# A change to a kernel

A Trainium2 kernel in raw Bass. Each change is traced through the code before it is run; then its result is given, and at the end why.

## The inputs

From the reference program:

~~~python
kernel_name = 'mk_vit_tower_cls_d1_tok_img768_r4_767b96'
~~~

The reference program's inputs, by name, type and shape:

~~~text
x: float32 [64, 64, 64, 3]
cls_tok: float32 [1, 1, 192]
L0_tok_W: float32 [768, 192]
L0_tok_b: float32 [192]
L0_tok_pos_emb: float32 [16, 192]
L0_attn_w_qkv: float32 [576, 192]
L0_attn_b_qkv: float32 [576]
L0_attn_w_out: float32 [192, 192]
L0_attn_b_out: float32 [192]
L0_ffn_weights_in: float32 [21, 192]
L0_ffn_weights_out: float32 [21, 192]
~~~

## The kernel

This version passes the check below. Parts that the changes do not touch are left out, as marked.

~~~python
import numpy as np
import concourse.bass as bass
from concourse import mybir
from contextlib import ExitStack
B, NP, D, PD = 64, 16, 192, 768
NT = NP + 1
H, HD = 12, 16
NODES = 21
NI = 10
LEAF = 15
FEAT = NODES + (NODES - 1 - NI) + (NODES - 1 - LEAF) + 1
P = 128
ST = 4
SB = B // ST
SC = SB * NT
KC = PD // P
C = D // 2
HC = H // 2
KR = NT * HC
TOK = SB * NP
QPAD = SC + 16
HA, HB = 8, 4
QH = 4
Q = H // QH
TILES = B * NP // P
ALLT = TILES + 1
FIRST = ((0, 1), (1, 2), (2, 4), (4, KC))
EPS = 1e-5
SCALING = HD ** -0.5
E = D + NODES
VW = C + HC
TF = 32
CUT = ((0, 107), (107, E - 107))
WARM = 8
CONSTS = 7
HB16 = SB // 2
def vit_block(nc, first_in, x_in, posb, w_qkv, w_out_in, bvo, cls_tok, w_node, small_in, out_patch, out_cls):
    fp32 = mybir.dt.float32
    ALU = mybir.AluOpType
    ACT = mybir.ActivationFunctionType
    AX = mybir.AxisListType
    v_scratch = nc.dram_tensor("v_scratch", (ST, P, 2 * D), fp32, kind="Internal").ap()
    vcls_scratch = nc.dram_tensor("vcls_scratch", (B, C), fp32, kind="Internal").ap()
    ctx = ExitStack()
    with ctx:
        def sb(name, shape):
            return ctx.enter_context(nc.sbuf_tensor(name, shape, fp32))
        def sem(name):
            return ctx.enter_context(nc.semaphore(name))
# ... lines 50 to 57 left out
        wn = sb("wn", [P, D])
# ... lines 59 to 68 left out
        h2x = sb("h2x", [P, ALLT, E])
        fin = sb("fin", [P, ALLT, D])
        hn = sb("hn", [P, 2, 2, D])
        hnc = sb("hnc", [B, D])
        stats = sb("stats", [P, 3, 6])
# ... lines 74 to 77 left out
        mv2 = sb("mv2", [P, ALLT, 2])
        ve2 = sb("ve2", [P, ALLT])
        rstd2 = sb("rstd2", [P, ALLT])
# ... lines 81 to 96 left out
        oT = sb("oT", [C + 1, 2, ST, 2, NP, HB16])
        oTc = sb("oTc", [C + 1, 2, B])
        lgs = sb("lgs", [P, ALLT, NODES])
        gel = sb("gel", [P, ALLT, TF])
        side = sb("side", [P, ALLT, NI, 2])
        path = sb("path", [P, ALLT, TF])
        ends = sb("ends", [P, ALLT])
        coef = sb("coef", [P, ALLT, TF])
        cT = sb("cT", [P, 3, P])
        warm_gelu = sb("warm_gelu", [P, 1])
        ps = ctx.enter_context(nc.psum_tensor("ps", [P, 8, 512], fp32))
        embedB = [ps[:, 3:5, 0:D], ps[:, 6:8, 0:D]] + [ps[:, b, 0:2 * D].rearrange("p (t d) -> p t d", t=2) for b in (5, 3)]
        idleB = ps[:, 2, 0:P]
        clsTB, meanB, woTB, trB = ps[:, 2], ps[:, 0], ps[:, 5], ps[:, 1]
        vclsB, w2B = ps[:, 1], ps[:, 5]
        valB = ps[:, 0, 0:2 * E].rearrange("p (t e) -> p t e", t=2)
        kaB, qaB, qbB = ps[:, 7], ps[:, 5], ps[:, 6]
# ... lines 114 to 121 left out
        treeB = [(2, 3, 4, 5), (0, 1), (6, 7, 2)]
# ... lines 123 to 129 left out
        out_done, pool_out_done = sem("out_done"), sem("pool_out_done")
# ... lines 131 to 134 left out
        pe_cT, pe_fin = sem("pe_cT"), sem("pe_fin")
        hcT_copied, hT_copied, woT_copied = sem("hcT_copied"), sem("hT_copied"), sem("woT_copied")
        kcls_copied, qk_copied, v_copied, lg_ready = sem("kcls_copied"), sem("qk_copied"), sem("v_copied"), sem("lg_ready")
        exp_done, pT_copied, oT_copied = sem("exp_done"), sem("pT_copied"), sem("oT_copied")
        gelu_done, cT_copied = sem("gelu_done"), sem("cT_copied")
        h_added, ve_ready, hn_ready, mask_ready = sem("h_added"), sem("ve_ready"), sem("hn_ready"), sem("mask_ready")
        winc_ready, w2_copied, vcls_copied, kda_ready = sem("winc_ready"), sem("w2_copied"), sem("vcls_copied"), sem("kda_ready")
        dif_ready, att_ready, h2_added, ve2_ready = sem("dif_ready"), sem("att_ready"), sem("h2_added"), sem("ve2_ready")
        scaled, path_ready, coef_ready, fin_ready, dve_step = sem("scaled"), sem("path_ready"), sem("coef_ready"), sem("fin_ready"), sem("dve_step")
        fin_copied = sem("fin_copied")
        consts_set, pool_consts, rstd_ready, std_ready, rstd2_ready = sem("consts_set"), sem("pool_consts"), sem("rstd_ready"), sem("std_ready"), sem("rstd2_ready")
        kdbc_ready, vd_zero, idle_set = sem("kdbc_ready"), sem("vd_zero"), sem("idle_set")
        pool_step = sem("pool_step")
        block = ctx.enter_context(nc.Block())
        def rows(t):
            return P if t < TILES else B
        def tokens(s):
            return TOK * s + B * min(s, 1)
        CLS = TOK
        def cls_places(ap):
            return ap.rearrange("p s (b n) -> p s b n", n=NT)[:, :, :, 0]
        def patch_places(ap):
            return ap.rearrange("p (t b n) -> p t b n", t=2, n=NT)[:, :, :, 1:]
        def by_image(ap):
            return ap.rearrange("p (t n b) -> p t b n", t=2, b=HB16)
        TREES = ((0, 4), (4, 2), (6, 3))
        def tree_path(eng, after, g, between=None):
            t0, nt = TREES[g]
            T = slice(t0, t0 + nt)
            src = h2x[:, T, D:D + NI]
            eng.tensor_scalar(side[:, T, :, 0], src, 0.0, None, ALU.is_le)
            after(eng.tensor_scalar(side[:, T, :, 1], src, 0.0, None, ALU.is_gt))
            eng.tensor_copy(path[:, T, 1:3], side[:, T, 0])
            def down(parents, a, n):
                return eng.tensor_tensor(path[:, T, 2 * a + 1:2 * (a + n) + 1].rearrange("p t (n e) -> p t n e", e=2),
                                         parents.unsqueeze(3).to_broadcast([P, nt, n, 2]),
                                         side[:, T, a:a + n], ALU.mult)
            after(down(side[:, T, 0], 1, 2))
            after(down(path[:, T, 3:7], 3, 4))
            if between is not None:
                between()
            if between is not None:
                eng.scalar_tensor_tensor(out=ends[:, T], in0=path[:, T, 7], scalar=6.0, in1=path[:, T, 8], op0=ALU.subtract, op1=ALU.add)
                after(down(path[:, T, 7:NI], 7, NI - 7))
                eng.tensor_copy(path[:, T, NODES:TF - 1], path[:, T, NI:NODES - 1])
                return eng.scalar_tensor_tensor(out=path[:, T, TF - 1], in0=path[:, T, NODES - 2], scalar=-1.0, in1=ends[:, T], op0=ALU.mult, op1=ALU.subtract)
            eng.tensor_tensor(ends[:, T], path[:, T, 7], path[:, T, 8], ALU.add)
            after(down(path[:, T, 7:NI], 7, NI - 7))
            eng.tensor_copy(path[:, T, NODES:TF - 1], path[:, T, NI:NODES - 1])
            after(eng.tensor_scalar(ends[:, T], ends[:, T], -1.0, 6.0, ALU.mult, ALU.add))
            return eng.tensor_tensor(path[:, T, TF - 1], ends[:, T], path[:, T, NODES - 2], ALU.subtract)
        def store_patches(eng, done, s, h):
            dst = out_patch[:, 2 * s + h].rearrange("(p t) d -> p t d", t=2)
            eng.dma_start(dst, fin[64 * h:64 * h + 64, 2 * s:2 * s + 2]).then_inc(done, 16)
        @block.sync
        def _(sp):
            def load_first(i):
                a, b = FIRST[i]
                sp.dma_start(first[:, a:b], first_in[:, a:b]).then_inc(in_first[i], 16)
            def store_values(s):
                sp.wait_ge(v_copied, s + 1)
                sp.dma_start(v_scratch[s], v_sb[:, s % 2].rearrange("p c t w -> p (c t w)")).then_inc(v_stored[s], 16)
            def load_values(s):
                sp.wait_ge(v_stored[s], 16)
                if s < 2:
                    sp.wait_ge(vd_zero, s + 1)
                else:
                    sp.wait_ge(pe_att, 2 * (s - 1))
                for n in range(HC):
                    src = v_scratch[s].rearrange("(n b) (g w) -> n (b g) w", b=HB16, w=C)[:, :, n * HD:(n + 1) * HD]
                    sp.dma_start(vd[NT * n + 1:NT * (n + 1), s % 2, :, n * HD:(n + 1) * HD], src).then_inc(v_back[s], 16)
            def store_cls_values():
                sp.wait_ge(vcls_copied, 1)
                sp.dma_start(vcls_scratch, vcls[:, 1]).then_inc(vcls_stored, 16)
            def spread_cls_values():
                sp.wait_ge(vcls_stored, 16)
                sp.wait_ge(vd_zero, 2)
                for n in range(HC):
                    dst = vd[NT * n:NT * n + 1, :, :, n * HD:(n + 1) * HD].rearrange("k i g d -> k (i g) d")
                    sp.dma_start(dst, vcls_scratch[:, n * HD:(n + 1) * HD].unsqueeze(0)).then_inc(vcls_spread, 16)
            load_first(0)
            load_first(2)
            sp.dma_start(x_sb[:, 0, 0:3], x_in[0, :, 0:3]).then_inc(in_x[1], 16)
            sp.dma_start(small[:], small_in).then_inc(in_small, 16)
            sp.dma_start(wox[0:C], w_out_in).then_inc(in_wox, 16)
            sp.dma_start(wox[C:C + 1, 1, 0:D], bvo[:, D:2 * D]).then_inc(in_wox, 16)
            sp.dma_start(wvx[0:C, :, 0:D], w_qkv[:, :, 2 * D:3 * D]).then_inc(in_wvx, 16)
            sp.dma_start(wvx[C:C + 1, 1, 0:D], bvo[:, 0:D]).then_inc(in_wvx, 16)
            sp.dma_start(wqk[0:C], w_qkv[:, :, 0:2 * D]).then_inc(in_wqk, 16)
            sp.dma_start(x_sb[:, 2], x_in[2]).then_inc(in_x[3], 16)
            for i in range(P // TF):
                sp.dma_start(wn[TF * i:TF * (i + 1)], w_node[0:TF]).then_inc(in_wnode, 16)
            store_cls_values()
            store_values(0)
            load_values(0)
            spread_cls_values()
            store_values(1)
            load_values(1)
            store_values(2)
            store_values(3)
            load_values(2)
            load_values(3)
            for s in range(ST):
                if s < 3:
                    sp.wait_ge(fin_copied, s + 1)
                else:
                    sp.wait_ge(fin_copied, 4)
                    sp.wait_ge(fin_ready, 1)
                store_patches(sp, out_done, s, 0)
                if s < 2:
                    store_patches(sp, out_done, s, 1)
            sp.wait_ge(out_done, 7 * 16)
            sp.wait_ge(pool_out_done, 2 * 16)
        @block.gpsimd
        def _(pool):
            def root(n, t0, nt, r):
                pool.wait_ge(ve_ready, n + 1)
                pool.tensor_tensor(rstd[0:r, t0:t0 + nt], ve[0:r, t0:t0 + nt], mhalf[0:r, 0:nt], ALU.pow).then_inc(rstd_ready, 1)
            def deviation(n, t0, nt, r):
                pool.wait_ge(rstd_ready, n + 1)
                pool.tensor_tensor(std[0:r, t0:t0 + nt], ve[0:r, t0:t0 + nt], rstd[0:r, t0:t0 + nt], ALU.mult).then_inc(std_ready, 1)
            def root2(s):
                pool.wait_ge(ve2_ready, s + 1)
                nt = 2 if s < ST - 1 else 3
                pool.tensor_tensor(rstd2[:, 2 * s:2 * s + nt], ve2[:, 2 * s:2 * s + nt], mhalf[:, 0:nt], ALU.pow).then_inc(rstd2_ready, 1)
            def spread_cls_key():
                pool.wait_ge(kcls_copied, 1)
                full = [64, ST, QH, SB]
                pool.tensor_tensor(kdb[:].rearrange("p s h (b n) -> p s h b n", n=NT)[:, :, :, :, 0],
                                   kclsb[:].unsqueeze(2).unsqueeze(3).to_broadcast(full),
                                   mask[0:64, 0:QH].unsqueeze(1).unsqueeze(3).to_broadcast(full), ALU.mult).then_inc(kdbc_ready, 1)
            steps = [0]
            def after(ins):
                steps[0] += 1
                ins.then_inc(pool_step, 1)
                pool.wait_ge(pool_step, steps[0])
            def path_of(g):
                pool.wait_ge(h2_added, (2, 3)[g])
                tree_path(pool, after, g).then_inc(path_ready, 1)
            pool.memset(mhalf[:], -0.5).then_inc(pool_consts, 1)
            pool.memset(qa[:, :, SC:], 0.0).then_inc(pool_consts, 1)
            pool.memset(qb[:, :, SC:], 0.0).then_inc(pool_consts, 1)
            pool.memset(path[:, :, 0:1], 0.0).then_inc(pool_consts, 1)
            pool.memset(gel[:, :, 0:1], 0.0).then_inc(pool_consts, 1)
            pool.wait_ge(pool_consts, 5)
            root(0, 0, 2, P)
            deviation(0, 0, 2, P)
            root(1, TILES, 1, B)
            deviation(1, TILES, 1, B)
            root(2, 2, 2, P)
            deviation(2, 2, 2, P)
            root(3, 4, 2, P)
            deviation(3, 4, 2, P)
            pool.wait_ge(in_small, 16)
            spread_cls_key()
            root(4, 6, 2, P)
            deviation(4, 6, 2, P)
            root2(0)
            path_of(0)
            root2(1)
            path_of(1)
            root2(2)
            root2(3)
            pool.wait_ge(fin_copied, 3)
            store_patches(pool, pool_out_done, 2, 1)
            pool.wait_ge(fin_ready, 2)
            pool.dma_start(out_cls, fin[0:B, TILES]).then_inc(pool_out_done, 16)
        @block.scalar
        def _(sc):
            def load_first(i):
                a, b = FIRST[i]
                sc.dma_start(first[:, a:b], first_in[:, a:b]).then_inc(in_first[i], 16)
            def clear_values(i):
                sc.wait_ge(idle_set, 1)
                sc.activation(vd[:, i, :, 0:C], idle[0:KR, 0:C].unsqueeze(1).to_broadcast([KR, 2 * SB, C]), ACT.Copy).then_inc(vd_zero, 1)
            def copy_hcT():
                sc.wait_ge(pe_hcT, 1)
                sc.activation(hnT[0:C, :, CLS:CLS + B], clsTB[0:C, 0:2 * B].rearrange("p (c q) -> p c q", c=2), ACT.Copy).then_inc(hcT_copied, 1)
            def copy_woT():
                sc.wait_ge(pe_woT, 1)
                sc.activation(woT[:], woTB[0:C, 0:2 * (D + 1)].rearrange("p (c e) -> p c e", c=2), ACT.Copy).then_inc(woT_copied, 1)
            def copy_hT(s):
                sc.wait_ge(pe_hT, s + 1)
                sc.activation(hnT[0:C, :, tokens(s):tokens(s) + TOK], trB[0:C].rearrange("p (c q) -> p c q", c=2), ACT.Copy).then_inc(hT_copied, 1)
            def copy_cls_key():
                sc.wait_ge(pe_q, 1)
                sc.wait_ge(in_small, 16)
                sc.activation(kclsb[:], qbB[64:P, CLS:CLS + 1], ACT.Copy).then_inc(kcls_copied, 1)
            def copy_keys(s):
                sc.wait_ge(pe_q, s + 1)
                for n in range(QH):
                    sc.activation(patch_places(kdb[:, s, n]), by_image(qbB[64:P, 0:TOK]), ACT.Copy, scale=mask[0:64, n:n + 1])
            def copy_queries(s):
                if s == 0:
                    sc.wait_ge(pool_consts, 5)
                    sc.activation(cls_places(qb[:, :, 0:SC]), qbB[0:64, CLS:CLS + 1].unsqueeze(2).to_broadcast([64, ST, SB]), ACT.Copy, scale=SCALING)
                    sc.activation(cls_places(qa[:, :, 0:SC]), qaB[:, CLS:CLS + 1].unsqueeze(2).to_broadcast([P, ST, SB]), ACT.Copy, scale=SCALING)
                sc.activation(patch_places(qb[:, s, 0:SC]), by_image(qbB[0:64, 0:TOK]), ACT.Copy, scale=SCALING)
                sc.activation(patch_places(qa[:, s, 0:SC]), by_image(qaB[:, 0:TOK]), ACT.Copy, scale=SCALING).then_inc(qk_copied, 1)
            def exps(s, i):
                sc.wait_ge(dif_ready, s + 1)
# ... lines 336 to 340 left out
            def copy_pT(s, i):
                sc.wait_ge(pe_pT, 2 * s + i + 1)
                if s:
                    sc.wait_ge(pe_att, 2 * (s - 1) + i + 1)
                sc.activation(pT[:, i], pTB[i][0:KR].rearrange("p (g q) -> p g q", g=4), ACT.Copy).then_inc(pT_copied, 1)
            def copy_oT(s, i):
                sc.wait_ge(pe_oT, 2 * s + i + 1)
                src = oTB[i][0:C].rearrange("p (c b q) -> p c b q", c=2, q=32)
                sc.activation(oT[0:C, :, s, i].rearrange("p c n b -> p c b n"), src[:, :, :, 1:NT], ACT.Copy)
                sc.activation(oTc[0:C, :, s * SB + i:(s + 1) * SB:2], src[:, :, :, 0], ACT.Copy).then_inc(oT_copied, 1)
            def gelus(g):
                t0, nt = TREES[g]
                sc.wait_ge(scaled, g + 1)
                parents = lgs[:, t0:t0 + nt, 0:NI].unsqueeze(3).to_broadcast([P, nt, NI, 2])
                sc.activation(gel[:, t0:t0 + nt, 1:NODES].rearrange("p t (n e) -> p t n e", e=2), parents, ACT.Gelu)
                sc.activation(gel[:, t0:t0 + nt, NODES:TF], lgs[:, t0:t0 + nt, NI:NODES], ACT.Gelu).then_inc(gelu_done, 1)
            def copy_cT(g):
                sc.wait_ge(pe_cT, g + 1)
                r = TF * TREES[g][1]
                sc.activation(cT[0:r, g], coefB[g][0:r], ACT.Copy).then_inc(cT_copied, 1)
            def copy_fin(b, pair):
                sc.wait_ge(pe_fin, 2 if pair == 2 else 1)
                sc.activation(fin[:, 2 * pair:2 * pair + 2], ps[:, b:b + 2, 0:D], ACT.Copy).then_inc(fin_copied, 1)
            def copy_fin_last():
                sc.wait_ge(pe_fin, 3)
                sc.activation(fin[:, 7], ps[:, 7, 0:D], ACT.Copy).then_inc(fin_copied, 1)
            load_first(1)
            load_first(3)
            sc.dma_start(pos[0:64], posb[0:P:2]).then_inc(in_pos, 16)
            sc.dma_start(pos[64:P, 1:3], posb[0:P:2, 1:3]).then_inc(in_pos, 16)
            sc.dma_start(x_sb[:, 0, 3:KC], x_in[0, :, 3:KC]).then_inc(in_x1b, 16)
            sc.dma_start(hx[0:B, TILES, 0:D], cls_tok.to_broadcast([B, D])).then_inc(in_cls, 16)
            sc.dma_start(x_sb[:, 1], x_in[1]).then_inc(in_x[2], 16)
            for j, (a, n) in enumerate(((0, P), (P, P), (2 * P, D - P), (P + D, D - P))):
                sc.dma_start(wqk[C:C + 1, 1, a:a + n].unsqueeze(2), small_in[0:n, P + j:P + j + 1].unsqueeze(0), allow_slow_non_contiguous=True).then_inc(in_bqk, 16)
            clear_values(0)
            clear_values(1)
# ... lines 378 to 410 left out
            copy_pT(3, 0)
            sc.activation(warm_gelu[:], mask[:, 0:1], ACT.Gelu)
            copy_pT(3, 1)
            copy_oT(2, 0)
            copy_oT(2, 1)
            copy_oT(3, 0)
            gelus(0)
            copy_oT(3, 1)
            copy_cT(0)
            gelus(1)
            copy_fin(2, 0)
            gelus(2)
            copy_cT(1)
            copy_fin(4, 1)
            copy_cT(2)
            copy_fin(0, 2)
            copy_fin_last()
            sc.wait_ge(fin_copied, 4)
            sc.wait_ge(fin_ready, 1)
            store_patches(sc, out_done, 3, 1)
        @block.vector
        def _(dve):
            steps = [0]
            def after(ins):
                steps[0] += 1
                ins.then_inc(dve_step, 1)
                dve.wait_ge(dve_step, steps[0])
            def sums(src, tiles, i0=0):
                for i, t in enumerate(tiles):
                    last = dve.bn_stats(stats[0:rows(t), i0 + i], src[0:rows(t), t, 0:D])
                return last
            def spreads(tiles, mv_, ve_, ve_sem):
                for i, t in enumerate(tiles):
                    last = dve.bn_aggr(mv_[0:rows(t), t], stats[0:rows(t), i])
                after(last)
                rr = rows(tiles[0])
                T = slice(tiles[0], tiles[-1] + 1)
                dve.tensor_scalar(ve_[0:rr, T], mv_[0:rr, T, 1], EPS, None, ALU.add).then_inc(ve_sem, 1)
            def cls_statistics():
                dve.wait_ge(in_cls, 16)
                after(sums(hx, (TILES,)))
                spreads((TILES,), mv, ve, ve_ready)
            def cls_norm():
                dve.wait_ge(rstd_ready, 2)
                dve.tensor_scalar(hnc[:], hx[0:B, TILES, 0:D], mv[0:B, TILES, 0:1], rstd[0:B, TILES:ALLT], ALU.subtract, ALU.mult).then_inc(hn_ready, 1)
            def masks():
                dve.wait_ge(in_small, 16)
                dve.tensor_tensor(mask4[:], mask[:, 0:QH], mask[:, QH:HA], ALU.add)
                dve.tensor_reduce(out=halfof[:], in_=ident[0:B, 0:B].rearrange("p (x c t) -> p c x t", c=2, t=2), axis=AX.XY, op=ALU.add)
            def position_bias():
                dve.wait_ge(in_pos, 32)
                dve.tensor_tensor(posbias[0:64], pos[0:64, 0], pos[0:64, 2], ALU.add)
                after(dve.tensor_tensor(posbias[64:P], pos[64:P, 1], pos[64:P, 2], ALU.add))
            def head_masks():
                after(dve.tensor_reduce(out=headof[:], in_=ident[0:KR, 0:KR].rearrange("p (h k) -> p h k", k=NT), axis=AX.X, op=ALU.add))
                dve.tensor_copy(vd[:, :, :, C:VW].rearrange("p i g h -> p (i g) h"),
                                headof[:].unsqueeze(1).to_broadcast([KR, 4 * SB, HC])).then_inc(mask_ready, 1)
            def add_pos(s):
                dve.wait_ge(pe_h, s + 1)
                dve.tensor_tensor(hx[:, 2 * s:2 * s + 2, 0:D], embedB[s], posbias[:].unsqueeze(1).to_broadcast([P, 2, D]), ALU.add).then_inc(h_added, 1)
            def statistics(s):
                dve.wait_ge(h_added, s + 1)
                after(sums(hx, (2 * s, 2 * s + 1)))
                spreads((2 * s, 2 * s + 1), mv, ve, ve_ready)
            def norm(s):
                dve.wait_ge(rstd_ready, s + 2 if s else 1)
                if s >= 2:
                    dve.wait_ge(pe_hT, s - 1)
                for t in range(2):
                    n = 2 * s + t
                    last = dve.tensor_scalar(hn[:, s % 2, t], hx[:, n, 0:D], mv[:, n, 0:1], rstd[:, n:n + 1], ALU.subtract, ALU.mult)
                last.then_inc(hn_ready, 1)
            def center_weights():
                dve.wait_ge(pe_mean, 1)
                dve.wait_ge(in_wox, 32)
                dve.tensor_tensor(wvx[0:C, :, D:E], wox[0:C, :, D:E], meanB[0:C, 0:NODES].unsqueeze(1).to_broadcast([C, 2, NODES]),
                                  ALU.subtract).then_inc(winc_ready, 1)
            def copy_w2():
                dve.wait_ge(pe_w2, 1)
                dve.tensor_copy(wox[0:C, 0, D:E], w2B[0:C, 0:NODES])
                dve.tensor_copy(wox[0:C + 1, 1, D:E], w2B[0:C + 1, NODES:2 * NODES]).then_inc(w2_copied, 1)
            def copy_vcls():
                dve.wait_ge(pe_vcls, 1)
                dve.wait_ge(std_ready, 2)
                after(dve.tensor_scalar(vcls[:, 0], vclsB[0:B, 0:C], halfof[:, 0:1], None, ALU.mult))
                dve.scalar_tensor_tensor(out=vcls[:, 1], in0=vclsB[64:P, 0:C], scalar=halfof[:, 1:2], in1=vcls[:, 0], op0=ALU.mult, op1=ALU.add)
                dve.tensor_scalar(hx[0:B, TILES, D:E], vclsB[64:P, C:C + NODES], std[0:B, TILES:ALLT], None, ALU.mult).then_inc(vcls_copied, 1)
            def copy_values(s):
                dve.wait_ge(pe_v, s + 1)
                if s >= 2:
                    dve.wait_ge(v_stored[s - 2], 16)
                dve.tensor_copy(v_sb[:, s % 2], valB[:, :, 0:D].rearrange("p t (c w) -> p c t w", c=2)).then_inc(v_copied, 1)
            def scale_own_logits(s):
                dve.wait_ge(std_ready, s + 2 if s else 1)
                T = slice(2 * s, 2 * s + 2)
                dve.tensor_tensor(hx[:, T, D:E], valB[:, :, D:E], std[:, T].unsqueeze(2).to_broadcast([P, 2, NODES]), ALU.mult).then_inc(lg_ready, 1)
            def spread_cls_key():
                dve.wait_ge(pe_ka, 1)
                full = [P, ST, QH, SB]
                dve.tensor_tensor(kda[:].rearrange("p s h (b n) -> p s h b n", n=NT)[:, :, :, :, 0],
                                  kaB[:, CLS:CLS + 1].unsqueeze(2).unsqueeze(3).to_broadcast(full),
                                  mask4[:].unsqueeze(1).unsqueeze(3).to_broadcast(full), ALU.mult)
# ... lines 513 to 520 left out
            def row_maxima(s):
                dve.wait_ge(pe_sc, s + 1)
                scores = scB.rearrange("p q (h k) -> p q h k", k=NT)
                after(dve.tensor_reduce(out=smax[:].rearrange("p (q h) -> p q h", q=Q), in_=scores, axis=AX.X, op=ALU.max))
# ... lines 525 to 530 left out
            def normalise(s, i):
                dve.wait_ge(pe_att, 2 * s + i + 1)
                after(dve.reciprocal(rinv[:, i].rearrange("p (g h) -> p g h", h=HC), attB[i][:, :, C:VW]))
                if s:
                    dve.wait_ge(pe_oT, 2 * (s - 1) + i + 1)
                dve.tensor_tensor(att[:, i].rearrange("p g (c h d) -> p (g c) h d", c=2, d=HD),
                                  attB[i][:, :, 0:C].rearrange("p g (h d) -> p g h d", d=HD),
                                  rinv[:, i].rearrange("p (g h) -> p g h", h=HC).unsqueeze(3).to_broadcast([P, 4, HC, HD]),
                                  ALU.mult).then_inc(att_ready, 1)
            def residual(s):
                dve.wait_ge(pe_o, s + 1)
                dve.tensor_tensor(h2x[:, 2 * s:2 * s + 2], outB, hx[:, 2 * s:2 * s + 2], ALU.add).then_inc(h2_added, 1)
            def residual_last(t):
                dve.wait_ge(pe_o, ST + t)
                dve.tensor_tensor(h2x[:, 6 + t], lastB[t], hx[:, 6 + t], ALU.add).then_inc(h2_added, 1)
            def cls_residual():
                dve.wait_ge(pe_oc, 1)
                for u, (a, n) in enumerate(CUT):
                    last = dve.tensor_tensor(h2x[0:B, TILES, a:a + n], clsoB[64 * u:64 * u + 64, 0:n], hx[0:B, TILES, a:a + n], ALU.add)
                last.then_inc(h2_added, 1)
            def statistics2(s):
                dve.wait_ge(h2_added, s + 1)
                after(sums(h2x, (2 * s, 2 * s + 1)))
                spreads((2 * s, 2 * s + 1), mv2, ve2, ve2_ready)
            def sums_last(i):
                dve.wait_ge(h2_added, ST + i)
                return sums(h2x, (6 + i,), i)
            def scale_logits(g):
                t0, nt = TREES[g]
                dve.wait_ge(rstd2_ready, (2, 3, 4)[g])
                dve.tensor_tensor(lgs[:, t0:t0 + nt], h2x[:, t0:t0 + nt, D:E], rstd2[:, t0:t0 + nt].unsqueeze(2).to_broadcast([P, nt, NODES]),
                                  ALU.mult).then_inc(scaled, 1)
            def coefficients(g):
                t0, nt = TREES[g]
                dve.wait_ge(gelu_done, g + 1)
                if g < 2:
                    dve.wait_ge(path_ready, g + 1)
                dve.tensor_tensor(coef[:, t0:t0 + nt], gel[:, t0:t0 + nt], path[:, t0:t0 + nt], ALU.mult).then_inc(coef_ready, 1)
            def finish_last():
                dve.wait_ge(pe_fin, 3)
                dve.tensor_tensor(fin[:, 6], ps[:, 6, 0:D], h2x[:, 6, 0:D], ALU.add).then_inc(fin_ready, 1)
                dve.tensor_tensor(fin[0:B, TILES], ps[0:B, 2, 0:D], h2x[0:B, TILES, 0:D], ALU.add).then_inc(fin_ready, 1)
            dve.memset(idle[:], 0.0).then_inc(idle_set, 1)
            dve.memset(hnT[C:C + 1, 1], 1.0).then_inc(consts_set, 1)
            dve.memset(oT[C:C + 1, 1], 1.0).then_inc(consts_set, 1)
            dve.memset(oTc[C:C + 1, 1], 1.0).then_inc(consts_set, 1)
            dve.memset(wvx[C:C + 1, 1, D:E], 0.0).then_inc(consts_set, 1)
            dve.memset(mv2[B:P, TILES], 1.0).then_inc(consts_set, 1)
            dve.memset(h2x[B:P, TILES, D:E], 0.0).then_inc(consts_set, 1)
            dve.memset(meanw[:], 1.0 / D).then_inc(consts_set, 1)
            dve.wait_ge(consts_set, CONSTS)
# ... lines 582 to 627 left out
            statistics2(0)
            normalise(2, 0)
            residual(1)
            normalise(2, 1)
            statistics2(1)
            normalise(3, 0)
            scale_logits(0)
            normalise(3, 1)
            coefficients(0)
            residual(2)
            statistics2(2)
            residual_last(0)
            sums_last(0)
            residual_last(1)
            sums_last(1)
            cls_residual()
            after(sums_last(2))
            spreads((6, 7, TILES), mv2, ve2, ve2_ready)
            scale_logits(1)
            def other_groups():
                coefficients(1)
                scale_logits(2)
            after(tree_path(dve, after, 2, other_groups))
            coefficients(2)
            finish_last()
        @block.tensor
        def _(pe):
            def idle_matmuls(n, bank=idleB):
                for _ in range(n):
                    pe.matmul(bank, idle[:], idle[:], start=True, stop=True)
# ... lines 658 to 681 left out
            def turn_cls():
                pe.wait_ge(hn_ready, 2)
                for c in range(2):
                    last = pe.transpose(clsTB[0:C, c * B:(c + 1) * B], hnc[:, c * C:(c + 1) * C], ident[0:B, 0:B])
                last.then_inc(pe_hcT, 1)
# ... lines 687 to 735 left out
            def project_tokens(s, dst, col):
                n = TOK if s else TOK + 1
                for c in range(2):
                    last = pe.matmul(dst[:, 0:n], wqk[0:C + c, c, col * P:(col + 1) * P], hnT[0:C + c, c, tokens(s):tokens(s) + n], start=(c == 0), stop=(c == 1))
                return last
# ... lines 741 to 773 left out
            def turn_probs(s, i):
                pe.wait_ge(exp_done, 2 * s + i + 1)
                if (s, i) == (1, 0):
                    pe.wait_ge(qk_copied, ST)
                elif s:
                    pe.wait_ge(pT_copied, 2 * s + i - 1)
                if s >= 2 and i:
                    pe.wait_ge(oT_copied, 2 * (s - 1))
                for g in range(4):
                    last = pe.transpose(pTB[i][0:KR, g * P:(g + 1) * P], ex[:, i, g], ident[:])
                last.then_inc(pe_pT, 1)
            def attend(s, i):
                pe.wait_ge(pT_copied, 2 * s + i + 1)
                if i == 0:
# ... lines 788 to 799 left out
                                             start=True, stop=True)
                last.then_inc(pe_att, 1)
            def turn_outputs(s, i):
                pe.wait_ge(att_ready, 2 * s + i + 1)
                if i:
                    pe.wait_ge(pT_copied, (4, 6, 8, 8)[s])
                elif s == 0:
                    pe.wait_ge(w2_copied, 1)
                else:
                    pe.wait_ge(oT_copied, 2 * s - 1)
                for c in range(2):
                    for g in range(2):
                        last = pe.transpose(oTB[i][0:C, (2 * c + g) * P:(2 * c + g + 1) * P], att[:, i, g, c * C:(c + 1) * C], ident[:])
                last.then_inc(pe_oT, 1)
            def out_tile(dst, s, t):
                for c in range(2):
                    last = pe.matmul(dst, oT[0:C + c, c, s, t].rearrange("p n b -> p (n b)"), wox[0:C + c, c], start=(c == 0), stop=(c == 1))
                return last
            def project_out(s):
                pe.wait_ge(oT_copied, 2 * (s + 1))
                if s == 0:
                    pe.wait_ge(dif_ready, ST)
                else:
                    pe.wait_ge(h2_added, s)
                out_tile(outB[:, 0], s, 0)
                out_tile(outB[:, 1], s, 1).then_inc(pe_o, 1)
            def project_last(t):
                pe.wait_ge(oT_copied, 2 * (ST - 1) + t + 1)
                out_tile(lastB[t], ST - 1, t).then_inc(pe_o, 1)
            def project_cls():
                pe.wait_ge(oT_copied, 2 * ST)
                pe.wait_ge(h2_added, ST)
                for c in range(2):
                    for u, (a, n) in enumerate(CUT):
                        last = pe.matmul(clsoB[64 * u:64 * u + 64, 0:n], oTc[0:C + c, c], wox[0:C + c, c, a:a + n], start=(c == 0), stop=(c == 1))
                last.then_inc(pe_oc, 1)
            def turn_coef(g):
                t0, nt = TREES[g]
                pe.wait_ge(coef_ready, g + 1)
                if g == 2:
                    pe.wait_ge(fin_copied, 1)
                pe.transpose(coefB[g][0:TF * nt], coef[:, t0:t0 + nt].rearrange("p t f -> p (t f)"), ident[:]).then_inc(pe_cT, 1)
            def carry(t, bank, added):
                pe.wait_ge(h2_added, added)
                if t == 7:
                    pe.wait_ge(cT_copied, 1)
                pe.matmul(ps[:, bank, 0:D], ident[:], h2x[:, t, 0:D], start=True, stop=False)
            def tree_out(g):
                t0, nt = TREES[g]
                pe.wait_ge(cT_copied, g + 1)
                if g == 0:
                    pe.wait_ge(in_wnode, 64)
                for i in range(nt):
                    fresh = t0 + i in (6, TILES)
                    last = pe.matmul(ps[:, treeB[g][i], 0:D], cT[TF * i:TF * (i + 1), g], wn[TF * i:TF * (i + 1)], start=fresh, stop=True)
                last.then_inc(pe_fin, 1)
            pe.wait_ge(idle_set, 1)
            idle_matmuls(WARM)
            project_first()
            project_second()
            turn_wout()
# ... lines 861 to 911 left out
            project_out(2)
            turn_outputs(3, 1)
            project_last(0)
            turn_coef(0)
            project_last(1)
            project_cls()
            carry(0, 2, ST + 1)
            carry(1, 3, ST + 1)
            carry(2, 4, ST + 1)
            carry(3, 5, ST + 2)
            tree_out(0)
            carry(4, 0, ST + 2)
            turn_coef(1)
            carry(5, 1, ST + 2)
            carry(7, 7, ST + 2)
            turn_coef(2)
            tree_out(1)
            tree_out(2)
def kernel(**inputs):
    import numpy as _np
    import concourse.bacc as _bacc
    from concourse import mybir as _mybir
    from concourse.bass_utils import run_bass_kernel_spmd as _run
    a = {k: _np.asarray(v) for k, v in inputs.items()}
    xt = a["x"].reshape(ST, SB, 4, 16, 4, 16, 3).transpose(3, 5, 6, 0, 2, 4, 1).reshape(KC, P, ST, SB * NP)
    xt = _np.ascontiguousarray(xt.transpose(2, 1, 0, 3))
    w_tok = a["L0_tok_W"].reshape(KC, P, D).transpose(1, 0, 2)
    first = _np.concatenate([w_tok, xt[0]], 2)
    pos = _np.repeat(a["L0_tok_pos_emb"], SB, 0).reshape(2, P, D)
    posb = _np.stack([pos[0], pos[1], _np.tile(a["L0_tok_b"], (P, 1))], 1)
    wq, wk, wv = _np.split(a["L0_attn_w_qkv"], 3)
    bq, bk, bv = _np.split(a["L0_attn_b_qkv"], 3)
    w = _np.concatenate([wq[:P], wk[:P], wq[P:], wk[P:], wv])
    w_qkv = w.T.reshape(2, C, 3 * D).transpose(1, 0, 2)
    last64 = [_np.concatenate([b[P:], b[P:]]) for b in (bq, bk)]
    b_qkv = _np.stack([bq[:P], bk[:P], last64[0], last64[1]], 1)
    w_out = a["L0_attn_w_out"].T.reshape(2, C, D).transpose(1, 0, 2)
    w_in = a["L0_ffn_weights_in"].T.reshape(2, C, NODES).transpose(1, 0, 2)
    w_node = a["L0_ffn_weights_out"][_np.minimum(_np.arange(FEAT), NODES - 1)]
    masks = _np.zeros((P, HA + HC), _np.float32)
    masks[_np.arange(P), _np.arange(P) // HD] = 1.0
    masks[_np.arange(P), HA + _np.arange(P) % HC] = 1.0
    small = _np.concatenate([_np.eye(P, dtype=_np.float32), b_qkv, masks], 1)
    arrays = {
        "first_in": first, "x_in": xt[1:], "posb": posb, "w_qkv": w_qkv, "w_out_in": _np.concatenate([w_out, w_in], 2),
        "bvo": _np.concatenate([bv, a["L0_attn_b_out"]]).reshape(1, 2 * D), "cls_tok": a["cls_tok"].reshape(1, D),
        "w_node": w_node, "small_in": small,
    }
    arrays = {k: _np.ascontiguousarray(v) for k, v in arrays.items()}
    nc = _bacc.Bacc("TRN2", target_bir_lowering=False, num_devices=1)
    f32 = _mybir.dt.float32
    args = {k: nc.dram_tensor(k, v.shape, f32, kind="ExternalInput").ap() for k, v in arrays.items()}
    out_patch = nc.dram_tensor("out_patch", (P, TILES, D), f32, kind="ExternalOutput").ap()
    out_cls = nc.dram_tensor("out_cls", (B, D), f32, kind="ExternalOutput").ap()
    vit_block(nc, out_patch=out_patch, out_cls=out_cls, **args)
    r = _run(nc, [arrays], core_ids=[0])
    patch, cls = r.results[0]["out_patch"], r.results[0]["out_cls"]
    patch = patch.reshape(8, SB, ST, 2, D).transpose(2, 1, 3, 0, 4).reshape(B, NP, D)
    return _np.concatenate([cls[:, None, :], patch], 1)
~~~

## The check

Each version is built for the chip and then run in the instruction-level simulator with its race detector on. The run must end, and the outputs must be finite and agree with the reference within bounds. A version can fail by a data race, a semaphore race, a deadlock, NaN or inf, wrong values, a read of memory that it has not written, or a refusal by the build. The simulator fills memory that was never written with NaN and refuses most reads of bytes that still belong to an earlier tile.

## Change 1, to the kernel above

~~~diff
--- before.py
+++ after.py
@@ -104,6 +104,8 @@
         coef = sb("coef", [P, ALLT, TF])
         cT = sb("cT", [P, 3, P])
         warm_gelu = sb("warm_gelu", [P, 1])
+        spread_out = sb("spread_out", [P, D])
+        moments = sb("moments", [P, 3])
         ps = ctx.enter_context(nc.psum_tensor("ps", [P, 8, 512], fp32))
         embedB = [ps[:, 3:5, 0:D], ps[:, 6:8, 0:D]] + [ps[:, b, 0:2 * D].rearrange("p (t d) -> p t d", t=2) for b in (5, 3)]
         idleB = ps[:, 2, 0:P]
@@ -141,7 +143,7 @@
         winc_ready, w2_copied, vcls_copied, kda_ready = sem("winc_ready"), sem("w2_copied"), sem("vcls_copied"), sem("kda_ready")
         dif_ready, att_ready, h2_added, ve2_ready = sem("dif_ready"), sem("att_ready"), sem("h2_added"), sem("ve2_ready")
         scaled, path_ready, coef_ready, fin_ready, dve_step = sem("scaled"), sem("path_ready"), sem("coef_ready"), sem("fin_ready"), sem("dve_step")
-        fin_copied = sem("fin_copied")
+        fin_copied, act_step, act_spread, oTc_copied = sem("fin_copied"), sem("act_step"), sem("act_spread"), sem("oTc_copied")
         consts_set, pool_consts, rstd_ready, std_ready, rstd2_ready = sem("consts_set"), sem("pool_consts"), sem("rstd_ready"), sem("std_ready"), sem("rstd2_ready")
         kdbc_ready, vd_zero, idle_set = sem("kdbc_ready"), sem("vd_zero"), sem("idle_set")
         pool_step = sem("pool_step")
@@ -234,15 +236,17 @@
             store_values(3)
             load_values(2)
             load_values(3)
-            for s in range(ST):
-                if s < 3:
-                    sp.wait_ge(fin_copied, s + 1)
-                else:
-                    sp.wait_ge(fin_copied, 4)
-                    sp.wait_ge(fin_ready, 1)
-                store_patches(sp, out_done, s, 0)
-                if s < 2:
-                    store_patches(sp, out_done, s, 1)
+            sp.wait_ge(fin_copied, 1)
+            store_patches(sp, out_done, 0, 0)
+            store_patches(sp, out_done, 0, 1)
+            sp.wait_ge(fin_copied, 2)
+            store_patches(sp, out_done, 1, 0)
+            sp.wait_ge(fin_copied, 3)
+            store_patches(sp, out_done, 2, 0)
+            sp.wait_ge(fin_copied, 4)
+            sp.wait_ge(fin_ready, 2)
+            store_patches(sp, out_done, 3, 0)
+            sp.dma_start(out_cls, fin[0:B, TILES]).then_inc(out_done, 16)
             sp.wait_ge(out_done, 7 * 16)
             sp.wait_ge(pool_out_done, 2 * 16)
         @block.gpsimd
@@ -255,6 +259,8 @@
                 pool.tensor_tensor(std[0:r, t0:t0 + nt], ve[0:r, t0:t0 + nt], rstd[0:r, t0:t0 + nt], ALU.mult).then_inc(std_ready, 1)
             def root2(s):
                 pool.wait_ge(ve2_ready, s + 1)
+                if s == 2:
+                    pool.wait_ge(act_spread, 1)
                 nt = 2 if s < ST - 1 else 3
                 pool.tensor_tensor(rstd2[:, 2 * s:2 * s + nt], ve2[:, 2 * s:2 * s + nt], mhalf[:, 0:nt], ALU.pow).then_inc(rstd2_ready, 1)
             def spread_cls_key():
@@ -275,8 +281,9 @@
             pool.memset(qa[:, :, SC:], 0.0).then_inc(pool_consts, 1)
             pool.memset(qb[:, :, SC:], 0.0).then_inc(pool_consts, 1)
             pool.memset(path[:, :, 0:1], 0.0).then_inc(pool_consts, 1)
-            pool.memset(gel[:, :, 0:1], 0.0).then_inc(pool_consts, 1)
-            pool.wait_ge(pool_consts, 5)
+            pool.memset(gel[:, 0:TREES[1][0], 0:1], 0.0).then_inc(pool_consts, 1)
+            pool.memset(coef[:, TREES[1][0]:, 0:1], 0.0).then_inc(pool_consts, 1)
+            pool.wait_ge(pool_consts, 6)
             root(0, 0, 2, P)
             deviation(0, 0, 2, P)
             root(1, TILES, 1, B)
@@ -295,10 +302,10 @@
             path_of(1)
             root2(2)
             root2(3)
+            pool.wait_ge(fin_copied, 2)
+            store_patches(pool, pool_out_done, 1, 1)
             pool.wait_ge(fin_copied, 3)
             store_patches(pool, pool_out_done, 2, 1)
-            pool.wait_ge(fin_ready, 2)
-            pool.dma_start(out_cls, fin[0:B, TILES]).then_inc(pool_out_done, 16)
         @block.scalar
         def _(sc):
             def load_first(i):
@@ -326,7 +333,7 @@
                     sc.activation(patch_places(kdb[:, s, n]), by_image(qbB[64:P, 0:TOK]), ACT.Copy, scale=mask[0:64, n:n + 1])
             def copy_queries(s):
                 if s == 0:
-                    sc.wait_ge(pool_consts, 5)
+                    sc.wait_ge(pool_consts, 6)
                     sc.activation(cls_places(qb[:, :, 0:SC]), qbB[0:64, CLS:CLS + 1].unsqueeze(2).to_broadcast([64, ST, SB]), ACT.Copy, scale=SCALING)
                     sc.activation(cls_places(qa[:, :, 0:SC]), qaB[:, CLS:CLS + 1].unsqueeze(2).to_broadcast([P, ST, SB]), ACT.Copy, scale=SCALING)
                 sc.activation(patch_places(qb[:, s, 0:SC]), by_image(qbB[0:64, 0:TOK]), ACT.Copy, scale=SCALING)
@@ -346,23 +353,40 @@
             def copy_oT(s, i):
                 sc.wait_ge(pe_oT, 2 * s + i + 1)
                 src = oTB[i][0:C].rearrange("p (c b q) -> p c b q", c=2, q=32)
-                sc.activation(oT[0:C, :, s, i].rearrange("p c n b -> p c b n"), src[:, :, :, 1:NT], ACT.Copy)
-                sc.activation(oTc[0:C, :, s * SB + i:(s + 1) * SB:2], src[:, :, :, 0], ACT.Copy).then_inc(oT_copied, 1)
-            def gelus(g):
-                t0, nt = TREES[g]
-                sc.wait_ge(scaled, g + 1)
+                sc.activation(oT[0:C, :, s, i].rearrange("p c n b -> p c b n"), src[:, :, :, 1:NT], ACT.Copy).then_inc(oT_copied, 1)
+                sc.activation(oTc[0:C, :, s * SB + i:(s + 1) * SB:2], src[:, :, :, 0], ACT.Copy).then_inc(oTc_copied, 1)
+            def variance():
+                t = 5
+                total, minus_mean, squares = [moments[:, j:j + 1] for j in range(3)]
+                sc.wait_ge(h2_added, 3)
+                sc.activation(spread_out[:], h2x[:, t, 0:D], ACT.Copy, accum_out=total).then_inc(act_step, 1)
+                sc.wait_ge(act_step, 1)
+                sc.activation(minus_mean, total, ACT.Copy, scale=-1.0 / D).then_inc(act_step, 1)
+                sc.wait_ge(act_step, 2)
+                sc.activation(spread_out[:], h2x[:, t, 0:D], ACT.Square, bias=minus_mean, accum_out=squares).then_inc(act_step, 1)
+                sc.wait_ge(act_step, 3)
+                sc.activation(ve2[:, t:t + 1], squares, ACT.Copy, scale=1.0 / D, bias=EPS).then_inc(act_spread, 1)
+            def gelus_first():
+                t0, nt = TREES[0]
+                sc.wait_ge(scaled, 1)
                 parents = lgs[:, t0:t0 + nt, 0:NI].unsqueeze(3).to_broadcast([P, nt, NI, 2])
                 sc.activation(gel[:, t0:t0 + nt, 1:NODES].rearrange("p t (n e) -> p t n e", e=2), parents, ACT.Gelu)
                 sc.activation(gel[:, t0:t0 + nt, NODES:TF], lgs[:, t0:t0 + nt, NI:NODES], ACT.Gelu).then_inc(gelu_done, 1)
+            def gelus(g):
+                t0, nt = TREES[g]
+                sc.wait_ge(rstd2_ready, g + 2)
+                for t in range(t0, t0 + nt):
+                    last = sc.activation(gel[:, t, 0:NODES], h2x[:, t, D:E], ACT.Gelu, scale=rstd2[:, t:t + 1])
+                last.then_inc(gelu_done, 1)
             def copy_cT(g):
                 sc.wait_ge(pe_cT, g + 1)
                 r = TF * TREES[g][1]
                 sc.activation(cT[0:r, g], coefB[g][0:r], ACT.Copy).then_inc(cT_copied, 1)
             def copy_fin(b, pair):
-                sc.wait_ge(pe_fin, 2 if pair == 2 else 1)
+                sc.wait_ge(pe_fin, pair + 1)
                 sc.activation(fin[:, 2 * pair:2 * pair + 2], ps[:, b:b + 2, 0:D], ACT.Copy).then_inc(fin_copied, 1)
             def copy_fin_last():
-                sc.wait_ge(pe_fin, 3)
+                sc.wait_ge(pe_fin, 4)
                 sc.activation(fin[:, 7], ps[:, 7, 0:D], ACT.Copy).then_inc(fin_copied, 1)
             load_first(1)
             load_first(3)
@@ -414,19 +438,20 @@
             copy_oT(2, 0)
             copy_oT(2, 1)
             copy_oT(3, 0)
-            gelus(0)
+            gelus_first()
             copy_oT(3, 1)
+            variance()
             copy_cT(0)
+            copy_fin(2, 0)
             gelus(1)
-            copy_fin(2, 0)
             gelus(2)
+            copy_fin(4, 1)
             copy_cT(1)
-            copy_fin(4, 1)
             copy_cT(2)
             copy_fin(0, 2)
             copy_fin_last()
             sc.wait_ge(fin_copied, 4)
-            sc.wait_ge(fin_ready, 1)
+            sc.wait_ge(fin_ready, 2)
             store_patches(sc, out_done, 3, 1)
         @block.vector
         def _(dve):
@@ -435,6 +460,10 @@
                 steps[0] += 1
                 ins.then_inc(dve_step, 1)
                 dve.wait_ge(dve_step, steps[0])
+            def mark(ins):
+                steps[0] += 1
+                ins.then_inc(dve_step, 1)
+                return steps[0]
             def sums(src, tiles, i0=0):
                 for i, t in enumerate(tiles):
                     last = dve.bn_stats(stats[0:rows(t), i0 + i], src[0:rows(t), t, 0:D])
@@ -549,25 +578,40 @@
                     last = dve.tensor_tensor(h2x[0:B, TILES, a:a + n], clsoB[64 * u:64 * u + 64, 0:n], hx[0:B, TILES, a:a + n], ALU.add)
                 last.then_inc(h2_added, 1)
             def statistics2(s):
+                tiles = (2 * s, 2 * s + 1) if s < 2 else (2 * s,)
                 dve.wait_ge(h2_added, s + 1)
-                after(sums(h2x, (2 * s, 2 * s + 1)))
-                spreads((2 * s, 2 * s + 1), mv2, ve2, ve2_ready)
+                after(sums(h2x, tiles))
+                spreads(tiles, mv2, ve2, ve2_ready)
             def sums_last(i):
                 dve.wait_ge(h2_added, ST + i)
-                return sums(h2x, (6 + i,), i)
-            def scale_logits(g):
-                t0, nt = TREES[g]
-                dve.wait_ge(rstd2_ready, (2, 3, 4)[g])
+                return mark(sums(h2x, (6 + i,), i))
+            def aggregate_last(i, summed):
+                dve.wait_ge(dve_step, summed)
+                return dve.bn_aggr(mv2[0:rows(6 + i), 6 + i], stats[0:rows(6 + i), i])
+            def spreads_last():
+                dve.tensor_scalar(ve2[:, 6:ALLT], mv2[:, 6:ALLT, 1], EPS, None, ALU.add).then_inc(ve2_ready, 1)
+            def scale_logits():
+                t0, nt = TREES[0]
+                dve.wait_ge(rstd2_ready, 2)
                 dve.tensor_tensor(lgs[:, t0:t0 + nt], h2x[:, t0:t0 + nt, D:E], rstd2[:, t0:t0 + nt].unsqueeze(2).to_broadcast([P, nt, NODES]),
                                   ALU.mult).then_inc(scaled, 1)
+            def coefficients_first():
+                t0, nt = TREES[0]
+                dve.wait_ge(gelu_done, 1)
+                dve.wait_ge(path_ready, 1)
+                dve.tensor_tensor(coef[:, t0:t0 + nt], gel[:, t0:t0 + nt], path[:, t0:t0 + nt], ALU.mult).then_inc(coef_ready, 1)
             def coefficients(g):
                 t0, nt = TREES[g]
+                T = slice(t0, t0 + nt)
                 dve.wait_ge(gelu_done, g + 1)
-                if g < 2:
-                    dve.wait_ge(path_ready, g + 1)
-                dve.tensor_tensor(coef[:, t0:t0 + nt], gel[:, t0:t0 + nt], path[:, t0:t0 + nt], ALU.mult).then_inc(coef_ready, 1)
+                if g == 1:
+                    dve.wait_ge(path_ready, 2)
+                dve.tensor_tensor(coef[:, T, 1:NODES].rearrange("p t (n e) -> p t n e", e=2),
+                                  gel[:, T, 0:NI].unsqueeze(3).to_broadcast([P, nt, NI, 2]),
+                                  path[:, T, 1:NODES].rearrange("p t (n e) -> p t n e", e=2), ALU.mult)
+                dve.tensor_tensor(coef[:, T, NODES:TF], gel[:, T, NI:NODES], path[:, T, NODES:TF], ALU.mult).then_inc(coef_ready, 1)
             def finish_last():
-                dve.wait_ge(pe_fin, 3)
+                dve.wait_ge(pe_fin, 4)
                 dve.tensor_tensor(fin[:, 6], ps[:, 6, 0:D], h2x[:, 6, 0:D], ALU.add).then_inc(fin_ready, 1)
                 dve.tensor_tensor(fin[0:B, TILES], ps[0:B, 2, 0:D], h2x[0:B, TILES, 0:D], ALU.add).then_inc(fin_ready, 1)
             dve.memset(idle[:], 0.0).then_inc(idle_set, 1)
@@ -631,23 +675,22 @@
             normalise(2, 1)
             statistics2(1)
             normalise(3, 0)
-            scale_logits(0)
+            scale_logits()
             normalise(3, 1)
-            coefficients(0)
+            coefficients_first()
             residual(2)
             statistics2(2)
             residual_last(0)
-            sums_last(0)
+            summed0 = sums_last(0)
             residual_last(1)
-            sums_last(1)
+            aggregate_last(0, summed0)
+            summed1 = sums_last(1)
             cls_residual()
-            after(sums_last(2))
-            spreads((6, 7, TILES), mv2, ve2, ve2_ready)
-            scale_logits(1)
-            def other_groups():
-                coefficients(1)
-                scale_logits(2)
-            after(tree_path(dve, after, 2, other_groups))
+            summed2 = sums_last(2)
+            aggregate_last(1, summed1)
+            after(aggregate_last(2, summed2))
+            spreads_last()
+            after(tree_path(dve, after, 2, lambda: coefficients(1)))
             coefficients(2)
             finish_last()
         @block.tensor
@@ -778,7 +821,7 @@
                 elif s:
                     pe.wait_ge(pT_copied, 2 * s + i - 1)
                 if s >= 2 and i:
-                    pe.wait_ge(oT_copied, 2 * (s - 1))
+                    pe.wait_ge(oTc_copied, 2 * (s - 1))
                 for g in range(4):
                     last = pe.transpose(pTB[i][0:KR, g * P:(g + 1) * P], ex[:, i, g], ident[:])
                 last.then_inc(pe_pT, 1)
@@ -803,10 +846,12 @@
                 pe.wait_ge(att_ready, 2 * s + i + 1)
                 if i:
                     pe.wait_ge(pT_copied, (4, 6, 8, 8)[s])
+                    if s == 3:
+                        pe.wait_ge(oTc_copied, 2 * s)
                 elif s == 0:
                     pe.wait_ge(w2_copied, 1)
                 else:
-                    pe.wait_ge(oT_copied, 2 * s - 1)
+                    pe.wait_ge(oTc_copied, 2 * s - 1)
                 for c in range(2):
                     for g in range(2):
                         last = pe.transpose(oTB[i][0:C, (2 * c + g) * P:(2 * c + g + 1) * P], att[:, i, g, c * C:(c + 1) * C], ident[:])
@@ -825,9 +870,11 @@
                 out_tile(outB[:, 1], s, 1).then_inc(pe_o, 1)
             def project_last(t):
                 pe.wait_ge(oT_copied, 2 * (ST - 1) + t + 1)
+                if t == 0:
+                    pe.wait_ge(oTc_copied, 2 * ST - 1)
                 out_tile(lastB[t], ST - 1, t).then_inc(pe_o, 1)
             def project_cls():
-                pe.wait_ge(oT_copied, 2 * ST)
+                pe.wait_ge(oTc_copied, 2 * ST)
                 pe.wait_ge(h2_added, ST)
                 for c in range(2):
                     for u, (a, n) in enumerate(CUT):
@@ -844,14 +891,14 @@
                 if t == 7:
                     pe.wait_ge(cT_copied, 1)
                 pe.matmul(ps[:, bank, 0:D], ident[:], h2x[:, t, 0:D], start=True, stop=False)
-            def tree_out(g):
-                t0, nt = TREES[g]
+            def tree_out(g, tiles):
+                t0 = TREES[g][0]
                 pe.wait_ge(cT_copied, g + 1)
                 if g == 0:
                     pe.wait_ge(in_wnode, 64)
-                for i in range(nt):
-                    fresh = t0 + i in (6, TILES)
-                    last = pe.matmul(ps[:, treeB[g][i], 0:D], cT[TF * i:TF * (i + 1), g], wn[TF * i:TF * (i + 1)], start=fresh, stop=True)
+                for t in tiles:
+                    i = t - t0
+                    last = pe.matmul(ps[:, treeB[g][i], 0:D], cT[TF * i:TF * (i + 1), g], wn[TF * i:TF * (i + 1)], start=t in (6, TILES), stop=True)
                 last.then_inc(pe_fin, 1)
             pe.wait_ge(idle_set, 1)
             idle_matmuls(WARM)
@@ -915,18 +962,19 @@
             turn_coef(0)
             project_last(1)
             project_cls()
+            carry(1, 3, ST)
             carry(0, 2, ST + 1)
-            carry(1, 3, ST + 1)
-            carry(2, 4, ST + 1)
+            tree_out(0, (0, 1))
+            carry(2, 4, ST)
             carry(3, 5, ST + 2)
-            tree_out(0)
+            tree_out(0, (2, 3))
             carry(4, 0, ST + 2)
+            carry(5, 1, ST + 2)
             turn_coef(1)
-            carry(5, 1, ST + 2)
             carry(7, 7, ST + 2)
             turn_coef(2)
-            tree_out(1)
-            tree_out(2)
+            tree_out(1, (4, 5))
+            tree_out(2, (6, 7, TILES))
 def kernel(**inputs):
     import numpy as _np
     import concourse.bacc as _bacc
~~~

### Trace

1. Hunks in order.
   - New SBUF `spread_out` [P,192] and `moments` [P,3], 780 bytes a partition together. New semaphores `act_step`, `act_spread`, `oTc_copied`.
   - SP stores are unrolled. `out_cls` moves from Pool to SP, and half 1 of pair 1 moves from SP to Pool.
   - `root2(2)` also waits for `act_spread`.
   - The Pool memset of `gel` column 0 covers tiles 0-3. A new memset covers `coef` column 0 of tiles 4-8. `pool_consts` goes to 6.
   - `copy_oT` signals twice. `variance` computes tile 5's variance on ScalarE. `gelus(g)` reads `h2x` with scale `rstd2`. The `pe_fin` waits are renumbered.
   - VectorE: `mark`, `aggregate_last`, `spreads_last`, and split `coefficients`.
   - TensorE: `oTc_copied` waits, `tree_out` with a tile list, and reordered carries.

2. Stores. SP issues 0/0, 0/1, 1/0, 2/0, 3/0 and cls, which is 6. ScalarE issues 3/1, which is 7. SP waits `7 * 16`. Pool issues 1/1 and 2/1, and SP waits `2 * 16`. Each count is complete. `fin_copied` follows ScalarE order: pair 0 → 1, pair 1 → 2, pair 2 → 3, tile 7 → 4. Pair 1 is stored at 2, and pair 2 at 3. Tile 6 and cls come from VectorE, whose increments 1 and 2 are both covered by `fin_ready` 2.

3. `pool_consts`: six memsets (mhalf, qa, qb, path, gel, coef), with both printed waits at 6. Does TensorE see `coef` column 0? For group 1, Pool waits 6, later increments `path_ready` 2, VectorE waits for that and then raises `coef_ready` 2. Group 2 follows on the same VectorE queue. The memset covers `TREES[1][0]:` = tiles 4 to 8. Tiles 0-3 get column 0 from gel × path = 0. All bytes are written before the transposes.

4. `variance`. It waits `h2_added` 3, which is `residual(2)`, the writer of tiles 4 and 5.
   - Instruction 1 gives total, with `act_step` 1 waited before instruction 2 reads it.
   - Instruction 2 gives -total/192, waited at 2.
   - Square with that bias sums (x-m)², waited at 3.
   - The last forms squares/192 + 1e-5.
   This matches `bn_aggr` plus EPS. The Trainium skill (VectorE page, DRAIN section) warns that a ScalarE accumulator output used by the next operation is stale with no semaphore. Here every dependent read has its wait. The second write of `spread_out` also follows wait 2. Copy with an immediate bias and scale, and Square with a [P,1] bias, fit `func(scale * in + bias)`.

5. `ve2`. `statistics2(2)` has tiles `(4,)`, so slice 4:5. ScalarE writes column 5. Pool reads 4:6 after `ve2_ready` 3 and `act_spread` 1. Nobody else needs `mv2` tile 5. `root2(3)` reads 6:9 after `ve2_ready` 4.

6. Last statistics. `stats` slot 0 was read by the aggregation of tile 4, and `after(last)` waits for it before `sums_last(0)` rewrites it. `summed0` = n, with `aggregate_last(0)` waiting n. `summed1` = n+1 and `summed2` = n+2; aggregates 1 and 2 wait for those. `after(aggregate_last(2, summed2))` then waits n+3. Could aggregates 0 and 1 be unfinished when `spreads_last` reads? VectorE is strict FIFO, aggregate 0 even precedes a waited mark, and the wait on aggregate 2 sits behind aggregate 1. Rows B:P of `mv2` tile 8 come from the memset of 1.0. All increments of `dve_step` are from one queue with a running count, so no other increment meets a wait.

7. Gelu and coefficients. `gelus(1)` waits `rstd2_ready` 3, with tiles 4-5 written by `root2(2)`. `gelus(2)` waits 4, which follows VectorE's sight of `h2_added` 6. It reads all 128 rows of tile 8: rows 64-127 of `h2x` D:E are memset 0 and `rstd2` is finite. Output columns 0:21 hold gelu of each logit. The first product repeats gel 0:10 twice onto coef 1:21 (20 elements). The second takes gel 10:21 onto 21:32 (11 against 11). This equals the old expanded form. For group 2, `after(tree_path(...))` completes path before `coefficients(2)`.

8. Split `oT_copied`. Output n of `oT` is signalled after the first activation, and the second still reads the same PSUM bank. Which writers of that bank relied on the old signal?
   - `turn_probs` (s≥2, i=1) now waits `oTc_copied` 2 or 4.
   - `turn_outputs(s,0)` waits `oTc_copied` 2s-1: 1, 3, 5, the earlier `oTB[0]` reader.
   - `turn_outputs(3,1)` waits 6, the reader (2,1). For s=1, 2 it waits `pT_copied` 6 and 8 as before; the ScalarE order behind those is left out.
   - `project_last(0)` adds 7, and `project_cls` waits 8.
   - `project_out` waits only `oT_copied` 2(s+1), and reads only `oT`.

9. Does `project_last(1)` write the bank of `oTB[1]` while the second activation of `copy_oT(3, 1)` reads it? It waits `oT_copied` 8 and not `oTc_copied` 8. The bank lists are left out. Printed waits give hints: `oTB[0]` waits `w2_copied`, hence bank 5. `project_cls` waits `h2_added` 4, which suits sharing with `lastB[0]`. `carry(0, 2, ST + 1)` keeps 5, the reader of `lastB[1]`, while bank 3 drops to 4. That places `lastB[1]` in bank 2. The bank of `oTB[1]` is not printed, but it is shared with `pTB[1]`, by the wait in `turn_probs`. It cannot be settled by a printed line; nothing printed shows a collision.

10. Carries. All follow `project_cls`, so `h2_added` ≥ 4 and `oTc_copied` 8 hold already. `carry(2, 4, ST)` also follows the wait for 5. Before `carry(3, 5, ...)`, `h2_added` 6 is waited. Does moving `turn_coef(1)` behind `carry(5, 1)` harm bank 1's flags? The earlier order let `carry(5, 1)` write with no `cT_copied` 2 wait, so a `coefB[1]` in bank 1 would already have collided with `copy_cT(1)`. The passing version had it clear. Bank 0 held an open carry across that transpose before too.

11. PSUM reuse at the end. `turn_coef(2)` waits `fin_copied` 1, when banks 2 and 3 have been copied. `tree_out(2)` writes bank 2 for tile 8 behind it. `tree_out` start is True only for 6 and 8, and tiles 0-5 and 7 have carries with `start=True` before them. `pe_fin`: 1 (tiles 0, 1), 2 (2, 3), 3 (4, 5), 4 (6-8). `copy_fin` waits pair+1, and the last consumers wait 4. These agree.

12. Deadlock. ScalarE: `gelus_first` needs `scaled` 1, whose `rstd2_ready` 2 does not depend on `variance`. `copy_oT(3, 1)` needs `pe_oT` 8, which needs `oTc_copied` 6 already issued. `copy_fin(2, 0)` needs `pe_fin` 1, from `cT_copied` 1 and `h2_added` 5. `gelus(1)` needs Pool after `act_spread`, and that is earlier on ScalarE. `gelus(2)` needs `ve2_ready` 4, issued before VectorE's wait on `gelu_done` 2. `copy_fin(4, 1)` needs `pe_fin` 2, which needs only `h2_added` 6. `copy_cT(1)` then follows `coef_ready` 2. No cycle appears.

13. Left out in part: attend, exps, the bank lists and ScalarE's middle order; no verdict on them. The printed counts, operands and values all close. The riskiest new access is tile 5's variance handed from ScalarE to Pool, closed by `pool.wait_ge(act_spread, 1)`. The residual risk is the unseen bank under `project_last(1)`. The forecast is a pass.

Verdict before the run: it passes the check (chance of passing: 86 in 100).

### Result

The version passed the check. It also gave the right result on a Trainium2 chip.

## Why change 1 passed

A near version failed with a data race:

~~~text
PsumBankConflict: PSUM bank conflict (core 0): PE WRITE(ps) and the earlier Activation READ(ps) both use PSUM bank 1, partitions 0-31, and nothing orders them: the earlier instruction is Activation instruction #75 and engine PE is only synchronized with Activation instructions through #74.
Prior Instruction I-331 : ACT Activation out=[dt.float32@oTc_set+33:[[128, 96], [64, 2], [2, 8]]] in=[dt.float32@ps_set+512:[[4096, 96], [32, 16]], 0, 1, 0] func=ActivationFunctionType.Copy  update:S[oTc_copied]++1
[cut]
~~~

From that version to this one:

~~~diff
--- before.py
+++ after.py
@@ -847,4 +847,6 @@
                 if i:
                     pe.wait_ge(pT_copied, (4, 6, 8, 8)[s])
+                    if s == 3:
+                        pe.wait_ge(oTc_copied, 2 * s)
                 elif s == 0:
                     pe.wait_ge(w2_copied, 1)
~~~

The easiest place to break is the split signal in `copy_oT`. `oT_copied` now rises after the first activation, while a second one, ending in `.then_inc(oTc_copied, 1)`, still reads the same PSUM bank. The last output transposes into `oTB[1]`, those of `turn_outputs(3, 1)`, need the second signal. `if s == 3:` with `pe.wait_ge(oTc_copied, 2 * s)` waits for 6, the sixth `oTc` copy, which is that of `copy_oT(2, 1)`.

The near version lacks exactly those two lines. Its message names an ACT read at `ps_set+512` (bank 1) with output `oTc_set+33`. As `s * SB + i` = 33 gives s = 2, i = 1, this is the second activation of `copy_oT(2, 1)`, #75. The PE write is not named; it is likely the transposes of `turn_outputs(3, 1)`.

PE was synchronized only through #74, likely by `project_out(2)` waiting for `oT_copied` 6. The `pT_copied` 8 wait does not help, because `copy_pT(3, 1)` precedes `copy_oT(2, 0)` on ScalarE. Before the split, `oT_copied` 6 covered both activations.

The deciding rule comes from the message: two engines' accesses to one bank and the same 32-partition quadrant (here bank 1, partitions 0-31) must be ordered. The Trainium skill's PSUM page says such overlap raises a hardware error on the chip.

The trace in hindsight. The forecast was right. Step 8 decided it: it lists the bank writers and closes `turn_outputs(3,1)` with value 6. Step 12 is false in one phrase: `pe_fin` 2 "needs only `h2_added` 6". `tree_out(0, (2, 3))` also needs `cT_copied` 1 and `in_wnode` 64; both were already met for `pe_fin` 1, so no cycle follows. Step 9 guessed at the left-out bank lists. The message puts `oTB[1]` in bank 1, and the pass shows that the checker saw no conflict under `project_last(1)`; the bank of `lastB[1]` stays unprinted. Steps 8 and 10 also leaned on unprinted ScalarE order and `coefB` banks. Step 13 ranked the variance hand-off as riskiest, while the near run shows the bank reuse was the tighter place.

To carry over. When one completion signal is split so that it rises before the last read of a PSUM bank, list every later writer of that bank and check that each is still ordered behind the last reader (for instance by a wait for that reader's signal), including writers formerly covered by another wait on the same queue.
